# A change to a kernel

A Trainium2 kernel in raw Bass. Each change is traced through the code before it is run; then its result is given, and at the end why.

## The inputs

From the reference program:

~~~python
kernel_name = 'mk_gnn_resnorm_d1_gnn_r32_0fced4'
_drawn_inputs = setup_inputs
def setup_inputs(seed: int=0):
    np.random.seed(seed)
    _w = jnp.asarray
    def _rec_inputs():
        import jax
        import jax.numpy as jnp
        _gk = jax.random.key(seed)
        x = -6.415e-05 + 1 * jax.random.normal(jax.random.fold_in(_gk, 1), (625, 512), jnp.float32)
        _s = jax.random.randint(jax.random.fold_in(_gk, 2), (10000,), 0, 625, jnp.int32)
        _d = jax.random.randint(jax.random.fold_in(_gk, 3), (10000,), 0, 625, jnp.int32)
        _loop = jnp.arange(625, dtype=jnp.int32)
        src = jnp.concatenate([_s, _d, _loop])
        dst = jnp.concatenate([_d, _s, _loop])
        _o = jnp.argsort(dst, stable=True)
        src = src[_o]
        dst = dst[_o]
        edge_type_8 = jax.random.randint(jax.random.fold_in(_gk, 12), (20625,), 0, 8, jnp.int32)
        return (x, src, dst, edge_type_8)
    x, src, dst, edge_type_8 = _rec_inputs()
    def _L0_gnn_setup():
        import jax, jax.numpy as jnp
        import numpy as np
        N = 625
        E = 5000
        D = 512
        R = 8
        key = jax.random.key(seed)
        ks = jax.random.split(key, 8)
        inp = {'input': jax.random.normal(ks[0], (N, D), dtype=jnp.float32), 'heads': jax.random.randint(ks[1], (E,), 0, N), 'tails': jax.random.randint(ks[2], (E,), 0, N), 'rel': jax.random.randint(ks[3], (E,), 0, R), 'W_self': jax.random.normal(ks[4], (D, D), dtype=jnp.float32) * 0.03, 'b_self': jnp.zeros((D,), dtype=jnp.float32), 'W_rel': jax.random.normal(ks[5], (2 * R, D, D), dtype=jnp.float32) * 0.03, 'b_rel': jnp.zeros((2 * R, D), dtype=jnp.float32)}
        return inp
    _L0_gnn_all = _L0_gnn_setup()
    _L0_gnn_in = {k: v for k, v in _L0_gnn_all.items() if k in ('W_self', 'b_self', 'W_rel', 'b_rel')}
    del _L0_gnn_all
    return {'x': x, 'src': src, 'dst': dst, 'edge_type_8': edge_type_8, 'L0_gnn_W_self': _L0_gnn_in['W_self'], 'L0_gnn_b_self': _L0_gnn_in['b_self'], 'L0_gnn_W_rel': _L0_gnn_in['W_rel'], 'L0_gnn_b_rel': _L0_gnn_in['b_rel']}
def setup_inputs(seed=0):
    import zlib
    import numpy as np
    out = dict(_drawn_inputs(seed))
    spreads = {'L0_gnn_b_self': (0.0, 0.379), 'L0_gnn_b_rel': (0.0, 0.1)}
    factors = {}
    for name, (base, spread) in spreads.items():
        noise = np.random.default_rng([zlib.crc32(name.encode()), seed]).standard_normal(out[name].shape)
        drawn = base * np.exp(spread * noise) if base else spread * noise
        out[name] = jnp.asarray(drawn.astype(out[name].dtype))
    for name, factor in factors.items():
        out[name] = (out[name] * factor).astype(out[name].dtype)
    return out
~~~

## The kernel

This version passes the check below. Parts that the changes do not touch are left out, as marked.

~~~python
import concourse.bass as bass
from concourse import mybir
from contextlib import ExitStack
N = 625
D = 512
R = 8
E = 20625
P = 128
NB = (N + P - 1) // P
NP = NB * P
KD = D // P
LASTP = N - (NB - 1) * P
EP = 125
ET = E // EP
CH_T = 11
CHUNKS = 16
CH_E = CH_T * EP
CH_S = CH_E + CH_E % 2
CH_BUF = 8
CH_LAG = 2
NO_BUCKET = 200.0
TS = 3
TW = 210
HALVES = CAP_T = 2
CAP = CAP_T * P
BUCKETS = R * NB * TS
COLS = BUCKETS * HALVES
MAX_ROUNDS = (E + CAP - 1) // CAP
SINGLES = 2 * R
SLOTS = 10
G1 = 2
G2 = 4
RB = 3
BPP = 28
BATCHES = (G2 - G1) * BPP
ET_R = BATCHES * RB
RING_B = 7
B_MADE = [3, 3, 3, 3, 3, 3, 3, 3, 4, 0]
B_USED = [0, 3, 3, 3, 3, 3, 3, 3, 3, 4]
assert sum(B_MADE) == sum(B_USED) == BPP and G1 * CH_BUF == CHUNKS and CH_BUF + CH_LAG == 2 * NB
GPR = SINGLES * NB
UPR = R * NB
X_SCALE = 2.0
W_SCALE = 32.0
H_SCALE = X_SCALE * W_SCALE
EPS = 1e-5
P2 = [("a", s) if s < 10 else (("h", (s - 10) // 2) if s % 2 == 0 else ("a", 10 + (s - 11) // 2))
      for s in range(20)]
P1C = [s - 3 if 3 <= s < 18 else None for s in range(20)]
A_STEPS = [(kind, hb) for hb in range(NB) for kind in ("A01", "A2", "T")]
def build(nc, x, xt, src, dst, et, w_self, b_self, w, b, out):
    f32, f16, i32 = mybir.dt.float32, mybir.dt.float16, mybir.dt.int32
    ALU = mybir.AluOpType
    ACT = mybir.ActivationFunctionType
    AX = mybir.AxisListType
    ds = bass.ds
    key_row = nc.dram_tensor("key_row", (CHUNKS, EP, CH_T), f16, kind="Internal").ap()
    ctx = ExitStack()
    with ctx:
        def sb(name, shape, dt):
            return ctx.enter_context(nc.sbuf_tensor(name, shape, dt))
        def sem(name):
            return ctx.enter_context(nc.semaphore(name))
        Hb = sb("Hb", [P, SLOTS, NB, 2, D], f16)
        def slot_f32(s, parts=P):
            return Hb[0:parts, s, :, :, :].rearrange("p m h d -> p (m h d)").bitcast(f32)
# ... lines 67 to 73 left out
        kbuf = rank_raw[:, 0:CH_BUF * CH_S].rearrange("p (c e) -> p c e", c=CH_BUF)[:, :, 0:CH_E]
        AB = sb("AB", [P, 2, 2, NB * NP], f16)
        A = [AB[:, p, 0, :].rearrange("p (m n) -> p m n", m=NB) for p in range(2)]
        AT = [AB[:, p, 1, :].rearrange("p (m n) -> p m n", m=NB) for p in range(2)]
        AB_flat = AB[:, :, :, :].rearrange("p a b n -> p (a b n)")
        scan = AB_flat[0:BUCKETS, 0:4 * CH_S].bitcast(f32).rearrange("p (c e) -> p c e", c=2)[:, :, 0:CH_E]
        RT_W = 2 * P + COLS
        route = AB_flat[0:EP, 0:RING_B * RB * RT_W].rearrange("p (b t w) -> p b t w", b=RING_B, t=RB)
        XT = sb("XT", [P, KD, 2, NP], f16)
# ... lines 83 to 100 left out
        key = sb("key", [EP, CHUNKS, CH_T], f16)
# ... lines 102 to 107 left out
        thresholds = sb("thresholds", [1, MAX_ROUNDS], f32)
        ident = sb("ident", [P, P], f16)
        ident_f = sb("ident_f", [P, P], f32)
        ones = sb("ones", [P, 2], f16)
        zeros = sb("zeros", [P, P], f16)
        zero_f = sb("zero_f", [P, 1], f32)
        offset = sb("offset", [P, 1], f32)
        carry = sb("carry", [P, 1], f32)
        total = sb("total", [P, 1], f32)
        most = sb("most", [1, 1], f32)
        over = sb("over", [1, MAX_ROUNDS], f32)
        rounds_f = sb("rounds_f", [1, 1], f32)
        rounds_i = sb("rounds_i", [1, 1], i32)
        stats = sb("stats", [P, NB, 6], f32)
        mv = sb("mv", [P, NB, 2], f32)
        sd = sb("sd", [P, NB], f32)
        rstd = sb("rstd", [P, NB], f32)
        bank = [ctx.enter_context(nc.psum_tensor(f"bank{i}", [P, 512], f32)) for i in range(8)]
        b_total, b_rank, b_heads, b_tails = bank[5], bank[6], bank[7], bank[5]
        b_h2, b_a = bank[5], bank[6]
        b_t = bank[7][:, 0:NP // 2].bitcast(f16).rearrange("p (m n) -> p m n", m=NB)
        edges_in = sem("edges_in")
# ... lines 130 to 133 left out
        key_out = sem("key_out")
# ... lines 135 to 144 left out
        key_done = sem("key_done")
# ... lines 146 to 148 left out
        h_lo = sem("h_lo")
        mask_done = sem("mask_done")
        scan_done = sem("scan_done")
        carry_done = sem("carry_done")
        m_done = sem("m_done")
        rank_mm = sem("rank_mm")
        total_done = sem("total_done")
        total_mm = sem("total_mm")
        round_step = sem("round_step")
        rounds_done = sem("rounds_done")
        rounds_read = sem("rounds_read")
        place_step = sem("place_step")
# ... lines 161 to 180 left out
        def gate(e):
            e.sem_inc(gates, 1)
        def rounds_loop(e):
            reg = e.alloc_register("rounds")
            e.reg_mov(reg, 1)
            return reg
        def p2_pairs(k, par):
            return 2 * k + par, (4 * k + 2 * par) % SLOTS
        @block.sync
        def _(sp):
            for k in range(KD):
                sp.dma_start(x_stage[:, k, :], xt[:, k, :]).then_inc(x_in[k], 16)
                sp.dma_start(wf[:, 1, k * D:(k + 1) * D], w_self[:, k * D:(k + 1) * D]).then_inc(x_in[k], 16)
            sp.dma_start(wf[:, 0, :], w[0, :, :]).then_inc(w_in[0], 16)
            sp.dma_start(bself, b_self.to_broadcast([P, D])).then_inc(bself_in, 16)
            reg = rounds_loop(sp)
            def load_w(S, s, slot):
                sp.wait_ge(w_lo, KD * S)
                sp.dma_start(wf[:, slot, :], w[ds(s, 1), :, :].rearrange("a p n -> (a p) n"))\
                    .then_inc(w_in[slot], 16)
            with sp.Fori(0, reg) as rnd:
                with sp.Fori(0, G1) as it:
                    load_w(rnd * SINGLES + it * 2 + 1, it * 2 + 1, 1)
                    load_w(rnd * SINGLES + it * 2 + 2, it * 2 + 2, 0)
                    sp.wait_ge(key_out, 16)
                    sp.wait_ge(out_done, rnd * (16 * NB) + 1)
                    for c in range(CH_BUF):
                        sp.wait_ge(rank_mm, rnd * CHUNKS + it * CH_BUF + c + 1)
                        sp.dma_start(kbuf[:, c, :],
                                     key_row[ds(it * CH_BUF + c, 1), :, :]
                                     .rearrange("c p t -> c (p t)").to_broadcast([BUCKETS, CH_E]))\
                            .then_inc(key_in[c], 16)
                with sp.Fori(G1, R - 1) as it:
                    load_w(rnd * SINGLES + it * 2 + 1, it * 2 + 1, 1)
                    load_w(rnd * SINGLES + it * 2 + 2, it * 2 + 2, 0)
                load_w(rnd * SINGLES + SINGLES - 1, SINGLES - 1, 1)
                load_w(rnd * SINGLES + SINGLES, 0, 0)
                sp.wait_ge(h_mm, rnd * GPR + GPR + NB)
                sp.dma_start(xn[:, 0:NB - 1, :],
                             x[0:(NB - 1) * P, :].rearrange("(m p) d -> p m d", p=P)).then_inc(xn_in, 16)
                sp.dma_start(xn[0:LASTP, NB - 1, :], x[(NB - 1) * P:N, :]).then_inc(xn_in, 16)
                for m in range(NB):
                    sp.wait_ge(o_done, rnd * NB + m + 1)
                    rows = P if m < NB - 1 else LASTP
                    sp.dma_start(out[m * P:m * P + rows, :], o[0:rows, m, :]).then_inc(out_done, 16)
                sp.wait_ge(rounds_done, rnd + 1)
                gate(sp)
                sp.reg_load(reg, rounds_i[0:1, 0:1])
                sp.sem_inc(rounds_read, 1)
                sp.wait_ge(out_done, rnd * (16 * NB) + 16 * NB + 1)
                gate(sp)
        @block.gpsimd
        def _(pool):
            pool.sem_inc(h_lo, 2)
            pool.sem_inc(m_done, 2)
            pool.memset(zero_f[:, :], 0.0).then_inc(const_step, 1)
            pool.memset(key[:, CHUNKS - 1, :], NO_BUCKET).then_inc(pads, 1)
            for a in (head1, tail1):
                pool.memset(a[:, ET:ET_R], 0.0).then_inc(pads, 1)
            pool.sem_inc(out_done, 1)
            iota = nc.gpsimd.iota
            iota(iota0[:, :], [[1, 256]], base=0, channel_multiplier=0,
                 allow_small_or_imprecise_dtypes=True).then_inc(const_done, 1)
            iota(iota1[:, :], [[1, 256]], base=1, channel_multiplier=0,
                 allow_small_or_imprecise_dtypes=True).then_inc(const_done, 1)
            iota(bucket_id[:, :], [[1, 1]], base=0, channel_multiplier=1,
                 allow_small_or_imprecise_dtypes=True).then_inc(const_done, 1)
# ... lines 248 to 259 left out
            def low(n, slot, gg, m):
                pool.wait_ge(h_hi, n + 1)
                nc.gpsimd.tensor_tensor(Hb[:, ds(slot, 1), m, 1, :].rearrange("p a d -> p (a d)"),
                                        t[:, gg % 2, :],
                                        Hb[:, ds(slot, 1), m, 0, :].rearrange("p a d -> p (a d)"),
                                        ALU.subtract).then_inc(h_lo, 1)
            with pool.Fori(0, reg) as rnd:
                with pool.Fori(0, G1) as it:
                    for gg in range(2 * NB):
                        if gg < CH_BUF:
                            pool.wait_ge(scan_done, rnd * CHUNKS + it * CH_BUF + gg + 1)
                            nc.gpsimd.tensor_tensor(kbuf[:, gg, :], scan[:, gg % 2, :], kbuf[:, gg, :],
                                                    ALU.mult).then_inc(m_done, 1)
                        low(rnd * GPR + it * (2 * NB) + gg, it * 2 + gg // NB, gg, gg % NB)
                with pool.Fori(G1, G2) as it:
                    B = 0
                    for gg in range(2 * NB):
                        for _ in range(B_MADE[gg]):
                            pool.wait_ge(route_oh, rnd * BATCHES + it * BPP + (B + 1 - G1 * BPP))
                            j = it * (BPP * RB) + (B * RB - G1 * BPP * RB)
                            nc.gpsimd.tensor_tensor(
# ... lines 281 to 295 left out
        def _(act):
# ... lines 297 to 303 left out
            def split_w(slot, k):
                nc.scalar.activation(whl[:, slot, 0, k * D:(k + 1) * D], wf[:, slot, k * D:(k + 1) * D],
                                     ACT.Copy, scale=W_SCALE).then_inc(w_hi, 1)
# ... lines 307 to 309 left out
                    .then_inc(x_hi, 1)
                nc.scalar.activation(whl[:, 1, 0, k * D:(k + 1) * D], wf[:, 1, k * D:(k + 1) * D], ACT.Copy,
                                     scale=W_SCALE).then_inc(x_hi, 1)
            act.wait_ge(w_in[0], 16)
            for k in range(KD):
                split_w(0, k)
            act.wait_ge(key_done, 1)
            act.dma_start(key_row.rearrange("c p t -> p c t"), key[:, :, :]).then_inc(key_out, 16)
            reg = rounds_loop(act)
            def next_w(S, s, m, slot, k):
                if k == 0:
                    act.wait_ge(w_in[slot], m * 16 + 16)
                    act.wait_ge(h_mm, NB * S)
                split_w(slot, k)
                if k == KD - 1:
                    act.wait_ge(h_t, NB * S)
                    act.dma_start(bias[:, slot, :], b[ds(s, 1), :].to_broadcast([P, D]))\
                        .then_inc(b_in[slot], 16)
            def high(n, slot, gg, m):
                act.wait_ge(h_t, n + NB + 1)
                nc.scalar.activation(Hb[:, ds(slot, 1), m, 0, :].rearrange("p a d -> p (a d)"),
                                     t[:, gg % 2, :], ACT.Copy).then_inc(h_hi, 1)
            def w_turn(rnd, G, gg):
                if gg < KD:
                    next_w(rnd * SINGLES + G * 2 + 1, G * 2 + 1, rnd * R + G, 1, gg)
                if NB <= gg < NB + KD:
                    next_w(rnd * SINGLES + G * 2 + 2, (G * 2 + 2) % SINGLES, rnd * R + G + 1, 0, gg - NB)
            def unit_step(U, kind, hb, par):
                if kind == "A01":
                    act.wait_ge(a_mm, U * 2 + 4)
                    nc.scalar.activation(A[par][:, hb, 0:2 * TW], b_a[:, 0:2 * TW], ACT.Copy)\
                        .then_inc(a_ev, 1)
                if kind == "A2":
                    act.wait_ge(a_mm, U * 2 + 5)
                    nc.scalar.activation(A[par][:, hb, 2 * TW:3 * TW], b_a[:, 0:TW], ACT.Copy)\
                        .then_inc(a_ev, 1)
            with act.Fori(0, reg) as rnd:
                with act.Fori(0, G1) as G:
                    for gg in range(2 * NB):
                        high(rnd * GPR + G * (2 * NB) + gg, G * 2 + gg // NB, gg, gg % NB)
                        w_turn(rnd, G, gg)
                with act.Fori(G1, G2) as G:
                    B = 0
                    for gg in range(2 * NB):
                        for _ in range(B_MADE[gg]):
                            act.wait_ge(route_oh, rnd * BATCHES + G * BPP + (B + 1 - G1 * BPP))
                            for i in range(RB):
                                j = G * (BPP * RB) + (B * RB + i - G1 * BPP * RB)
# ... lines 358 to 360 left out
                            last.then_inc(route_h, 1)
                            B += 1
                        high(rnd * GPR + G * (2 * NB) + gg, G * 2 + gg // NB, gg, gg % NB)
                        w_turn(rnd, G, gg)
                G = G2
                for s in range(20):
                    if s % 2:
                        gg = s // 2
                        high(rnd * GPR + G * 2 * NB + gg, G * 2 + gg // NB, gg, gg % NB)
                        w_turn(rnd, G, gg)
                    if P1C[s] is not None:
                        kind, hb = A_STEPS[P1C[s]]
                        unit_step(rnd * UPR + hb, kind, hb, 0)
                def relation(i, k, par, with_h):
                    for what, j in P2:
                        if what == "a":
                            kind, hb = A_STEPS[j]
                            unit_step(rnd * UPR + (i + 1) * NB + hb, kind, hb, 1 - par)
                        elif with_h:
                            gg = par * NB + j
                            high(rnd * GPR + k * (2 * NB) + SLOTS * NB + gg, k * 2 + par, gg, j)
                            w_turn(rnd, k + SLOTS // 2, gg)
                with act.Fori(0, 3) as k:
                    relation(k * 2, k, 0, True)
                    relation(k * 2 + 1, k, 1, True)
# ... lines 386 to 402 left out
        def _(dve):
# ... lines 404 to 408 left out
            def step(ins):
                steps[0] += 1
                ins.then_inc(small, 1)
                dve.wait_ge(small, steps[0])
            def x_part(k):
                dve.wait_ge(x_hi, 2 * k + 2)
                v.scalar_tensor_tensor(XT[:, k, 1, :], x_stage[:, k, :], X_SCALE, XT[:, k, 0, :],
                                       ALU.mult, ALU.subtract)
                v.scalar_tensor_tensor(whl[:, 1, 1, k * D:(k + 1) * D], wf[:, 1, k * D:(k + 1) * D], W_SCALE,
                                       whl[:, 1, 0, k * D:(k + 1) * D], ALU.mult, ALU.subtract)\
                    .then_inc(x_lo, 1)
            dve.wait_ge(edges_in, 48)
            dve.wait_ge(pads, 3)
            step(v.tensor_scalar(hb_f[:, :], si[:, :], float(P), None, ALU.is_ge))
            for i in range(2, NB):
                step(v.scalar_tensor_tensor(hb_f[:, :], si[:, :], float(P * i), hb_f[:, :], ALU.is_ge, ALU.add))
            step(v.tensor_scalar(ts_f[:, :], di[:, :], float(TW), None, ALU.is_ge))
            step(v.scalar_tensor_tensor(ts_f[:, :], di[:, :], float(2 * TW), ts_f[:, :], ALU.is_ge, ALU.add))
            step(v.scalar_tensor_tensor(tmp_f[:, :], ei[:, :], float(NB * TS), ts_f[:, :], ALU.mult, ALU.add))
            v.scalar_tensor_tensor(key[:, :, :].rearrange("p c t -> p (c t)")[:, 0:ET], hb_f[:, :], float(TS),
                                   tmp_f[:, :], ALU.mult, ALU.add).then_inc(key_done, 1)
            for k in range(KD):
                x_part(k)
            step(v.tensor_scalar(head1[:, 0:ET], si[:, :], 1.0, None, ALU.add))
            step(v.scalar_tensor_tensor(head1[:, 0:ET], hb_f[:, :], -float(P), head1[:, 0:ET], ALU.mult, ALU.add))
            step(v.tensor_scalar(tail1[:, 0:ET], di[:, :], 1.0, None, ALU.add))
            step(v.scalar_tensor_tensor(tail1[:, 0:ET], ts_f[:, :], -float(TW), tail1[:, 0:ET], ALU.mult, ALU.add))
            def split_w(n, slot, k):
                dve.wait_ge(w_hi, n * KD + (k + 1))
                v.scalar_tensor_tensor(whl[:, slot, 1, k * D:(k + 1) * D], wf[:, slot, k * D:(k + 1) * D],
                                       W_SCALE, whl[:, slot, 0, k * D:(k + 1) * D],
                                       ALU.mult, ALU.subtract).then_inc(w_lo, 1)
# ... lines 441 to 452 left out
            def evacuate(rnd, G, gg, source, shift=0):
                n = rnd * GPR + G * (2 * NB) + (gg + shift)
                if gg % NB == 0:
                    m = rnd * R + G + shift // (2 * NB)
                    dve.wait_ge(b_in[gg // NB], m * 16 + 16)
                dve.wait_ge(h_mm, n + NB + 1)
                dve.wait_ge(h_lo, n + 1)
                v.scalar_tensor_tensor(t[:, gg % 2, :], bias[:, gg // NB % 2, :], H_SCALE, source[:, :],
                                       ALU.mult, ALU.add).then_inc(h_t, 1)
            def w_turn(rnd, G, gg):
                if gg < KD:
                    split_w(rnd * SINGLES + G * 2 + 1, 1, gg)
                if NB <= gg < NB + KD:
                    split_w(rnd * SINGLES + G * 2 + 2, 0, gg - NB)
            def count_chunk(rnd, it, c):
                C = rnd * CHUNKS + it * CH_BUF + c
                dve.wait_ge(key_in[c], rnd * (16 * G1) + it * 16 + 16)
                v.tensor_scalar(kbuf[:, c, :], kbuf[:, c, :], bucket_id[0:BUCKETS, :], None, ALU.is_equal)\
                    .then_inc(mask_done, 1)
                dve.wait_ge(mask_done, C + 1)
                dve.wait_ge(m_done, C + 1)
                dve.wait_ge(carry_done, rnd * (CHUNKS + 1) + it * CH_BUF + c + 1)
                v.tensor_tensor_scan(scan[:, c % 2, :], kbuf[:, c, :],
                                     zero_f[0:BUCKETS, :].to_broadcast([BUCKETS, CH_E]),
                                     carry[0:BUCKETS, :], ALU.add, ALU.add).then_inc(scan_done, 1)
                dve.wait_ge(scan_done, C + 1)
                v.tensor_copy(carry[0:BUCKETS, :], scan[:, c % 2, CH_E - 1:CH_E]).then_inc(carry_done, 1)
            def one_hots(U, u_local, par):
                dve.wait_ge(a_mm, U * 2 + 1)
                T = TS * HALVES
                v.tensor_tensor(ohh[:, par, :, :], iota1[:, 0:P].unsqueeze(1).to_broadcast([P, T, P]),
                                edges[:, 0, ds(u_local * T, T)].unsqueeze(2).to_broadcast([P, T, P]),
                                ALU.is_equal)
                for j in range(T):
                    c = u_local * T + j
                    last = v.tensor_scalar(oht[:, par, j, :], iota1[:, 0:TW], edges[:, 1, ds(c, 1)], None,
                                           ALU.is_equal)
                last.then_inc(a_oh, 1)
            def transposes_out(U, hb, par):
                dve.wait_ge(t_mm, U + 1)
                v.tensor_copy(AT[par][:, :, hb * P:(hb + 1) * P], b_t).then_inc(t_ev, 1)
            with dve.Fori(0, reg) as rnd:
                v.tensor_copy(carry[0:BUCKETS, :], offset[0:BUCKETS, :]).then_inc(carry_done, 1)
                with dve.Fori(0, G1) as it:
                    for gg in range(2 * NB):
                        if gg < CH_BUF:
                            count_chunk(rnd, it, gg)
                        evacuate(rnd, it, gg, bank[gg % NB])
                        w_turn(rnd, it, gg)
                dve.wait_ge(carry_done, rnd * (CHUNKS + 1) + CHUNKS + 1)
                v.tensor_tensor(total[0:BUCKETS, :], carry[0:BUCKETS, :], offset[0:BUCKETS, :], ALU.subtract)\
                    .then_inc(total_done, 1)
                dve.wait_ge(total_done, rnd + 1)
                v.tensor_scalar(offset[:, :], offset[:, :], -float(CAP), None, ALU.add).then_inc(round_step, 1)
                dve.wait_ge(rank_mm, rnd * CHUNKS + CHUNKS + CH_BUF)
                v.tensor_scalar(half[:, :], b_rank[0:EP, 0:ET_R], float(P + 1), None, ALU.is_ge)\
                    .then_inc(place_step, 1)
                dve.wait_ge(place_step, rnd * 3 + 1)
                v.scalar_tensor_tensor(lo1[:, :], half[:, :], -float(P), b_rank[0:EP, 0:ET_R], ALU.mult, ALU.add)\
                    .then_inc(place_step, 1)
                v.scalar_tensor_tensor(col[:, :], key[:, :, :].rearrange("p c t -> p (c t)")[:, 0:ET_R], float(HALVES),
                                       half[:, :], ALU.mult, ALU.add).then_inc(place_step, 1)
                dve.wait_ge(total_mm, rnd + 1)
                v.tensor_reduce(most[:, :], b_total[0:1, 0:BUCKETS], AX.X, ALU.max).then_inc(round_step, 1)
                dve.wait_ge(round_step, rnd * 4 + 2)
                v.tensor_scalar(over[:, :], thresholds[:, :], most[0:1, 0:1], None, ALU.is_lt)\
                    .then_inc(round_step, 1)
                dve.wait_ge(round_step, rnd * 4 + 3)
                v.tensor_reduce(rounds_f[:, :], over[:, :], AX.X, ALU.add).then_inc(round_step, 1)
                dve.wait_ge(round_step, rnd * 4 + 4)
                dve.wait_ge(rounds_read, rnd * 4 + 1)
                v.tensor_copy(rounds_i[:, :], rounds_f[:, :]).then_inc(rounds_done, 1)
                dve.wait_ge(place_step, rnd * 3 + 3)
                gate(dve)
                with dve.Fori(G1, G2) as it:
                    B = 0
                    for gg in range(2 * NB):
# ... lines 530 to 539 left out
                                                       ALU.is_equal)
                            last.then_inc(route_oh, 1)
                            B += 1
                        evacuate(rnd, it, gg, bank[gg % NB])
                        w_turn(rnd, it, gg)
                dve.wait_ge(route_mm, rnd * BATCHES + BATCHES + RING_B)
                for p in range(2):
                    v.memset(A[p][:, :, TS * TW:NP], 0.0)
                v.tensor_copy(edges[:, 0, :], b_heads[:, 0:COLS]).then_inc(sorted_done, 1)
                v.tensor_copy(edges[:, 1, :], b_tails[:, 0:COLS]).then_inc(sorted_done, 1)
                dve.wait_ge(sorted_done, rnd * 2 + 2)
                G = G2
                U = rnd * UPR
                one_hots(U, 0, 0)
                one_hots(U + 1, 1, 1)
                for s in range(20):
                    if s % 2:
                        gg = s // 2
                        evacuate(rnd, 0, gg, bank[gg % NB], G * 2 * NB)
# ... lines 559 to 565 left out
                def relation(i, k, par, with_h):
                    u = (i + 1) * NB
                    up = (1 + par) % 2
                    one_hots(rnd * UPR + u, u, up)
                    one_hots(rnd * UPR + u + 1, u + 1, 1 - up)
                    for what, j in P2:
                        if what == "a":
                            kind, hb = A_STEPS[j]
                            if kind == "T":
                                transposes_out(rnd * UPR + u + hb, hb, 1 - par)
                            if kind == "A2" and hb + 2 < NB:
                                one_hots(rnd * UPR + u + hb + 2, u + hb + 2, (up + hb) % 2)
                        elif with_h:
                            gg = par * NB + j
                            evacuate(rnd, k, gg, b_h2, SLOTS * NB)
                            w_turn(rnd, k + SLOTS // 2, gg)
# ... lines 582 to 585 left out
                def messages(m):
                    dve.wait_ge(out_mm, rnd * NB + m + 1)
                    v.tensor_tensor(acc[:, m, :], acc[:, m, :], bank[m][:, :], ALU.add).then_inc(acc_ev, 1)
                def fin(m, n):
                    dve.wait_ge(fin_step, rnd * (5 * NB) + m * 5 + n)
# ... lines 591 to 604 left out
                def normalise(m):
                    rows = P if m < NB - 1 else LASTP
                    dve.wait_ge(sd_first, 1)
                    dve.wait_ge(sd_done, rnd * NB + m + 1)
                    v.reciprocal(rstd[0:rows, m:m + 1], sd[0:rows, m:m + 1]).then_inc(fin_step, 1)
                    fin(m, 5)
                    v.tensor_scalar(o[0:rows, m, :], y[0:rows, m, :], mv[0:rows, m, 0:1],
                                    rstd[0:rows, m:m + 1], ALU.subtract, ALU.mult).then_inc(o_done, 1)
# ... lines 613 to 623 left out
        def _(pe):
# ... lines 625 to 627 left out
            def h_products(dest, m, wslot, part=None):
                mm = []
                for k in range(KD):
                    for xh, wh in ((0, 0), (0, 1), (1, 0)):
                        mm.append((k, xh, wh))
                todo = mm if part is None else mm[part * 6:part * 6 + 6]
                for k, xh, wh in todo:
                    last = nc.tensor.matmul(dest[:, :], XT[:, k, xh, m * P:(m + 1) * P],
                                            whl[:, wslot, wh, k * D:(k + 1) * D],
                                            start=(k, xh, wh) == mm[0], stop=(k, xh, wh) == mm[-1])
                if part != 0:
                    last.then_inc(h_mm, 1)
# ... lines 640 to 650 left out
            def group(n, S, gg, part=None):
                if part != 1:
                    if gg % NB == 0:
                        pe.wait_ge(w_lo, S * KD + 2 * KD)
                    pe.wait_ge(h_t, n + 1)
                h_products(bank[gg % NB], gg % NB, gg // NB, part)
            def unit_step(U, kind, hb, par, up):
                if kind == "A01":
                    pe.wait_ge(a_oh, U + 1)
                    pe.wait_ge(a_ev, U * 2 + 1)
                    for j in range(2 * HALVES):
                        ts = j // HALVES
                        last = nc.tensor.matmul(b_a[:, ts * TW:(ts + 1) * TW], ohh[:, up, j, :], oht[:, up, j, :],
                                                start=j % HALVES == 0, stop=j % HALVES == HALVES - 1)
                    last.then_inc(a_mm, 1)
                if kind == "A2":
                    pe.wait_ge(a_ev, U * 2 + 2)
                    for j in range(2 * HALVES, 3 * HALVES):
                        last = nc.tensor.matmul(b_a[:, 0:TW], ohh[:, up, j, :], oht[:, up, j, :],
                                                start=j % HALVES == 0, stop=j % HALVES == HALVES - 1)
                    last.then_inc(a_mm, 1)
                if kind == "T":
                    pe.wait_ge(a_ev, U * 2 + 3)
                    pe.wait_ge(t_ev, U + 1)
                    for tb in range(NB):
                        last = nc.tensor.transpose(b_t[:, tb, :], A[par][:, hb, tb * P:(tb + 1) * P], ident[:, :])
                    last.then_inc(t_mm, 1)
            with pe.Fori(0, reg) as rnd:
                pe.wait_ge(acc_ev, rnd * NB + 1)
                gate(pe)
                with pe.Fori(0, G1) as it:
                    for gg in range(2 * NB):
                        group(rnd * GPR + it * (2 * NB) + gg, rnd * SINGLES + it * 2 + gg // NB, gg)
                        c = gg - CH_LAG
                        if c < 0:
                            continue
                        pe.wait_ge(m_done, rnd * CHUNKS + it * CH_BUF + c + 3)
                        tiles = kbuf[:, c, :].rearrange("b (p t) -> b t p", t=CH_T)
                        for i in range(CH_T):
                            last = nc.tensor.matmul(b_rank[0:EP, ds(it * (CH_BUF * CH_T) + c * CH_T + i, 1)],
                                                    tiles[:, i, :], ones[0:BUCKETS, 0:1],
                                                    start=True, stop=True)
                        last.then_inc(rank_mm, 1)
                pe.wait_ge(total_done, rnd + 1)
                nc.tensor.matmul(b_total[0:1, 0:BUCKETS], total[0:BUCKETS, :], ident_f[0:BUCKETS, 0:BUCKETS],
                                 start=True, stop=True).then_inc(total_mm, 1)
                pe.wait_ge(round_step, rnd * 4 + 2)
                for dest in (b_heads, b_tails):
                    nc.tensor.matmul(dest[:, 0:COLS], zeros[:, :], whl[:, 0, 0, 0:COLS], start=True, stop=False,
                                     skip_group_check=True)
                with pe.Fori(G1, G2) as it:
                    B = 0
# ... lines 703 to 713 left out
                                                        start=False, stop=False, skip_group_check=True)
                            last.then_inc(route_mm, 1)
                            B += 1
                G = G2
                for s in range(20):
                    gg = s // 2
                    group(rnd * GPR + G * 2 * NB + gg, rnd * SINGLES + G * 2 + gg // NB, gg, s % 2)
                    if P1C[s] is not None:
                        kind, hb = A_STEPS[P1C[s]]
                        unit_step(rnd * UPR + hb, kind, hb, 0, hb % 2)
                pe.wait_ge(h_t, rnd * GPR + SLOTS * NB + NB)
                for m in range(NB):
                    nc.tensor.matmul(bank[m][:, :], zeros[:, :], whl[:, 0, 0, 0:D], start=True, stop=False,
                                     skip_group_check=True)
                def relation(i, k, slot, par, build_next, with_h):
                    up = (1 + par) % 2
                    pe.wait_ge(t_ev, rnd * UPR + (i + 1) * NB + 1)
                    pe.wait_ge(h_lo, rnd * GPR + (i * 2 + 1) * NB + 2)
                    for s, (what, j) in enumerate(P2):
                        if s == 10:
                            pe.wait_ge(h_lo, rnd * GPR + (i * 2 + 2) * NB + 2)
                        d, nb = s // 10, s % 10 // 2
                        lhs = (AT, A)[d][par]
                        for kb in ((0, 1, 2), (3, 4))[s % 2]:
                            for hl in range(2):
                                last = nc.tensor.matmul(
                                    bank[nb][:, :], lhs[:, kb, nb * P:(nb + 1) * P],
                                    Hb[:, ds(slot + d, 1), kb, hl, :].rearrange("p a d -> p (a d)"),
                                    start=False, stop=not build_next and s == 10 + nb * 2 + 1,
                                    skip_group_check=True)
                        if not build_next and s >= 10 and s % 2:
                            last.then_inc(out_mm, 1)
                        if what == "a" and build_next:
                            kind, hb = A_STEPS[j]
                            unit_step(rnd * UPR + (i + 1) * NB + hb, kind, hb, 1 - par, (up + hb) % 2)
                        if what == "h" and with_h:
                            if j == 0:
                                pe.wait_ge(w_lo, rnd * (SINGLES * KD) + k * (2 * KD) + (SLOTS + par + 2) * KD)
                            pe.wait_ge(h_t, rnd * GPR + k * (2 * NB) + (SLOTS * NB + par * NB + j + NB))
                            h_products(b_h2, j, par)
# ... lines 754 to 762 left out
def kernel(**inputs):
# ... lines 764 to 767 left out
    def tiles(a):
        return np.ascontiguousarray(np.asarray(a).reshape(EP, ET))
    def weights(a):
        a = np.asarray(a)
        a = np.swapaxes(a, -1, -2).reshape(*a.shape[:-2], KD, P, D)
        return np.ascontiguousarray(np.swapaxes(a, -2, -3).reshape(*a.shape[:-3], P, KD * D))
# ... lines 774 to 790 left out
    args = [nc.dram_tensor(k, v.shape, mybir.dt.from_np(v.dtype), kind="ExternalInput").ap()
            for k, v in arrays.items()]
    out = nc.dram_tensor("out_dram", (N, D), mybir.dt.float32, kind="ExternalOutput").ap()
# ... lines 794 to 797 left out
~~~

## The check

Each version is built for the chip and then run in the instruction-level simulator with its race detector on. The run must end, and the outputs must be finite and agree with the reference within bounds. A version can fail by a data race, a semaphore race, a deadlock, NaN or inf, wrong values, a read of memory that it has not written, or a refusal by the build. The simulator fills memory that was never written with NaN and refuses most reads of bytes that still belong to an earlier tile.

## Change 1, to the kernel above

~~~diff
--- before.py
+++ after.py
@@ -18,6 +18,7 @@
 CH_S = CH_E + CH_E % 2
 CH_BUF = 8
 CH_LAG = 2
+SCANS = 4
 NO_BUCKET = 200.0
 TS = 3
 TW = 210
@@ -76,7 +77,7 @@
         A = [AB[:, p, 0, :].rearrange("p (m n) -> p m n", m=NB) for p in range(2)]
         AT = [AB[:, p, 1, :].rearrange("p (m n) -> p m n", m=NB) for p in range(2)]
         AB_flat = AB[:, :, :, :].rearrange("p a b n -> p (a b n)")
-        scan = AB_flat[0:BUCKETS, 0:4 * CH_S].bitcast(f32).rearrange("p (c e) -> p c e", c=2)[:, :, 0:CH_E]
+        scan = AB_flat[0:BUCKETS, 0:2 * SCANS * CH_S].bitcast(f32).rearrange("p (c e) -> p c e", c=SCANS)[:, :, 0:CH_E]
         RT_W = 2 * P + COLS
         route = AB_flat[0:EP, 0:RING_B * RB * RT_W].rearrange("p (b t w) -> p b t w", b=RING_B, t=RB)
         XT = sb("XT", [P, KD, 2, NP], f16)
@@ -112,7 +113,6 @@
         zeros = sb("zeros", [P, P], f16)
         zero_f = sb("zero_f", [P, 1], f32)
         offset = sb("offset", [P, 1], f32)
-        carry = sb("carry", [P, 1], f32)
         total = sb("total", [P, 1], f32)
         most = sb("most", [1, 1], f32)
         over = sb("over", [1, MAX_ROUNDS], f32)
@@ -123,7 +123,7 @@
         sd = sb("sd", [P, NB], f32)
         rstd = sb("rstd", [P, NB], f32)
         bank = [ctx.enter_context(nc.psum_tensor(f"bank{i}", [P, 512], f32)) for i in range(8)]
-        b_total, b_rank, b_heads, b_tails = bank[5], bank[6], bank[7], bank[5]
+        b_rank, b_total, b_heads, b_tails = bank[6], bank[6][:, ET_R:ET_R + BUCKETS], bank[7], bank[5]
         b_h2, b_a = bank[5], bank[6]
         b_t = bank[7][:, 0:NP // 2].bitcast(f16).rearrange("p (m n) -> p m n", m=NB)
         edges_in = sem("edges_in")
@@ -149,7 +149,6 @@
         h_lo = sem("h_lo")
         mask_done = sem("mask_done")
         scan_done = sem("scan_done")
-        carry_done = sem("carry_done")
         m_done = sem("m_done")
         rank_mm = sem("rank_mm")
         total_done = sem("total_done")
@@ -184,8 +183,6 @@
             reg = e.alloc_register("rounds")
             e.reg_mov(reg, 1)
             return reg
-        def p2_pairs(k, par):
-            return 2 * k + par, (4 * k + 2 * par) % SLOTS
         @block.sync
         def _(sp):
             for k in range(KD):
@@ -200,8 +197,6 @@
                     .then_inc(w_in[slot], 16)
             with sp.Fori(0, reg) as rnd:
                 with sp.Fori(0, G1) as it:
-                    load_w(rnd * SINGLES + it * 2 + 1, it * 2 + 1, 1)
-                    load_w(rnd * SINGLES + it * 2 + 2, it * 2 + 2, 0)
                     sp.wait_ge(key_out, 16)
                     sp.wait_ge(out_done, rnd * (16 * NB) + 1)
                     for c in range(CH_BUF):
@@ -210,6 +205,9 @@
                                      key_row[ds(it * CH_BUF + c, 1), :, :]
                                      .rearrange("c p t -> c (p t)").to_broadcast([BUCKETS, CH_E]))\
                             .then_inc(key_in[c], 16)
+                        if c == CH_BUF // 2 - 1:
+                            load_w(rnd * SINGLES + it * 2 + 1, it * 2 + 1, 1)
+                    load_w(rnd * SINGLES + it * 2 + 2, it * 2 + 2, 0)
                 with sp.Fori(G1, R - 1) as it:
                     load_w(rnd * SINGLES + it * 2 + 1, it * 2 + 1, 1)
                     load_w(rnd * SINGLES + it * 2 + 2, it * 2 + 2, 0)
@@ -232,7 +230,7 @@
         @block.gpsimd
         def _(pool):
             pool.sem_inc(h_lo, 2)
-            pool.sem_inc(m_done, 2)
+            pool.sem_inc(m_done, SCANS)
             pool.memset(zero_f[:, :], 0.0).then_inc(const_step, 1)
             pool.memset(key[:, CHUNKS - 1, :], NO_BUCKET).then_inc(pads, 1)
             for a in (head1, tail1):
@@ -268,7 +266,7 @@
                     for gg in range(2 * NB):
                         if gg < CH_BUF:
                             pool.wait_ge(scan_done, rnd * CHUNKS + it * CH_BUF + gg + 1)
-                            nc.gpsimd.tensor_tensor(kbuf[:, gg, :], scan[:, gg % 2, :], kbuf[:, gg, :],
+                            nc.gpsimd.tensor_tensor(kbuf[:, gg, :], scan[:, gg % SCANS, :], kbuf[:, gg, :],
                                                     ALU.mult).then_inc(m_done, 1)
                         low(rnd * GPR + it * (2 * NB) + gg, it * 2 + gg // NB, gg, gg % NB)
                 with pool.Fori(G1, G2) as it:
@@ -310,11 +308,12 @@
                     .then_inc(x_hi, 1)
                 nc.scalar.activation(whl[:, 1, 0, k * D:(k + 1) * D], wf[:, 1, k * D:(k + 1) * D], ACT.Copy,
                                      scale=W_SCALE).then_inc(x_hi, 1)
+                if k == 1:
+                    act.wait_ge(key_done, 1)
+                    act.dma_start(key_row.rearrange("c p t -> p c t"), key[:, :, :]).then_inc(key_out, 16)
             act.wait_ge(w_in[0], 16)
             for k in range(KD):
                 split_w(0, k)
-            act.wait_ge(key_done, 1)
-            act.dma_start(key_row.rearrange("c p t -> p c t"), key[:, :, :]).then_inc(key_out, 16)
             reg = rounds_loop(act)
             def next_w(S, s, m, slot, k):
                 if k == 0:
@@ -346,11 +345,12 @@
             with act.Fori(0, reg) as rnd:
                 with act.Fori(0, G1) as G:
                     for gg in range(2 * NB):
+                        w_turn(rnd, G, gg)
                         high(rnd * GPR + G * (2 * NB) + gg, G * 2 + gg // NB, gg, gg % NB)
-                        w_turn(rnd, G, gg)
                 with act.Fori(G1, G2) as G:
                     B = 0
                     for gg in range(2 * NB):
+                        w_turn(rnd, G, gg)
                         for _ in range(B_MADE[gg]):
                             act.wait_ge(route_oh, rnd * BATCHES + G * BPP + (B + 1 - G1 * BPP))
                             for i in range(RB):
@@ -361,13 +361,12 @@
                             last.then_inc(route_h, 1)
                             B += 1
                         high(rnd * GPR + G * (2 * NB) + gg, G * 2 + gg // NB, gg, gg % NB)
-                        w_turn(rnd, G, gg)
                 G = G2
                 for s in range(20):
                     if s % 2:
                         gg = s // 2
+                        w_turn(rnd, G, gg)
                         high(rnd * GPR + G * 2 * NB + gg, G * 2 + gg // NB, gg, gg % NB)
-                        w_turn(rnd, G, gg)
                     if P1C[s] is not None:
                         kind, hb = A_STEPS[P1C[s]]
                         unit_step(rnd * UPR + hb, kind, hb, 0)
@@ -378,8 +377,8 @@
                             unit_step(rnd * UPR + (i + 1) * NB + hb, kind, hb, 1 - par)
                         elif with_h:
                             gg = par * NB + j
+                            w_turn(rnd, k + SLOTS // 2, gg)
                             high(rnd * GPR + k * (2 * NB) + SLOTS * NB + gg, k * 2 + par, gg, j)
-                            w_turn(rnd, k + SLOTS // 2, gg)
                 with act.Fori(0, 3) as k:
                     relation(k * 2, k, 0, True)
                     relation(k * 2 + 1, k, 1, True)
@@ -422,12 +421,13 @@
             step(v.tensor_scalar(hb_f[:, :], si[:, :], float(P), None, ALU.is_ge))
             for i in range(2, NB):
                 step(v.scalar_tensor_tensor(hb_f[:, :], si[:, :], float(P * i), hb_f[:, :], ALU.is_ge, ALU.add))
+            x_part(0)
             step(v.tensor_scalar(ts_f[:, :], di[:, :], float(TW), None, ALU.is_ge))
             step(v.scalar_tensor_tensor(ts_f[:, :], di[:, :], float(2 * TW), ts_f[:, :], ALU.is_ge, ALU.add))
             step(v.scalar_tensor_tensor(tmp_f[:, :], ei[:, :], float(NB * TS), ts_f[:, :], ALU.mult, ALU.add))
             v.scalar_tensor_tensor(key[:, :, :].rearrange("p c t -> p (c t)")[:, 0:ET], hb_f[:, :], float(TS),
                                    tmp_f[:, :], ALU.mult, ALU.add).then_inc(key_done, 1)
-            for k in range(KD):
+            for k in range(1, KD):
                 x_part(k)
             step(v.tensor_scalar(head1[:, 0:ET], si[:, :], 1.0, None, ALU.add))
             step(v.scalar_tensor_tensor(head1[:, 0:ET], hb_f[:, :], -float(P), head1[:, 0:ET], ALU.mult, ALU.add))
@@ -464,19 +464,19 @@
                     split_w(rnd * SINGLES + G * 2 + 1, 1, gg)
                 if NB <= gg < NB + KD:
                     split_w(rnd * SINGLES + G * 2 + 2, 0, gg - NB)
-            def count_chunk(rnd, it, c):
-                C = rnd * CHUNKS + it * CH_BUF + c
+            def mask_chunk(rnd, it, c):
                 dve.wait_ge(key_in[c], rnd * (16 * G1) + it * 16 + 16)
                 v.tensor_scalar(kbuf[:, c, :], kbuf[:, c, :], bucket_id[0:BUCKETS, :], None, ALU.is_equal)\
                     .then_inc(mask_done, 1)
+            def count_chunk(rnd, it, c):
+                C = rnd * CHUNKS + it * CH_BUF + c
                 dve.wait_ge(mask_done, C + 1)
                 dve.wait_ge(m_done, C + 1)
-                dve.wait_ge(carry_done, rnd * (CHUNKS + 1) + it * CH_BUF + c + 1)
-                v.tensor_tensor_scan(scan[:, c % 2, :], kbuf[:, c, :],
+                dve.wait_ge(scan_done, C + rnd + 1)
+                v.tensor_tensor_scan(scan[:, c % SCANS, :], kbuf[:, c, :],
                                      zero_f[0:BUCKETS, :].to_broadcast([BUCKETS, CH_E]),
-                                     carry[0:BUCKETS, :], ALU.add, ALU.add).then_inc(scan_done, 1)
-                dve.wait_ge(scan_done, C + 1)
-                v.tensor_copy(carry[0:BUCKETS, :], scan[:, c % 2, CH_E - 1:CH_E]).then_inc(carry_done, 1)
+                                     scan[:, (c - 1) % SCANS, CH_E - 1:CH_E], ALU.add, ALU.add)\
+                    .then_inc(scan_done, 1)
             def one_hots(U, u_local, par):
                 dve.wait_ge(a_mm, U * 2 + 1)
                 T = TS * HALVES
@@ -492,16 +492,20 @@
                 dve.wait_ge(t_mm, U + 1)
                 v.tensor_copy(AT[par][:, :, hb * P:(hb + 1) * P], b_t).then_inc(t_ev, 1)
             with dve.Fori(0, reg) as rnd:
-                v.tensor_copy(carry[0:BUCKETS, :], offset[0:BUCKETS, :]).then_inc(carry_done, 1)
+                v.tensor_copy(scan[:, SCANS - 1, CH_E - 1:CH_E], offset[0:BUCKETS, :]).then_inc(scan_done, 1)
                 with dve.Fori(0, G1) as it:
+                    mask_chunk(rnd, it, 0)
+                    count_chunk(rnd, it, 0)
                     for gg in range(2 * NB):
-                        if gg < CH_BUF:
-                            count_chunk(rnd, it, gg)
                         evacuate(rnd, it, gg, bank[gg % NB])
+                        if gg + 1 < CH_BUF:
+                            mask_chunk(rnd, it, gg + 1)
                         w_turn(rnd, it, gg)
-                dve.wait_ge(carry_done, rnd * (CHUNKS + 1) + CHUNKS + 1)
-                v.tensor_tensor(total[0:BUCKETS, :], carry[0:BUCKETS, :], offset[0:BUCKETS, :], ALU.subtract)\
-                    .then_inc(total_done, 1)
+                        if gg + 1 < CH_BUF:
+                            count_chunk(rnd, it, gg + 1)
+                dve.wait_ge(scan_done, rnd * (CHUNKS + 1) + CHUNKS + 1)
+                v.tensor_tensor(total[0:BUCKETS, :], scan[:, SCANS - 1, CH_E - 1:CH_E], offset[0:BUCKETS, :],
+                                ALU.subtract).then_inc(total_done, 1)
                 dve.wait_ge(total_done, rnd + 1)
                 v.tensor_scalar(offset[:, :], offset[:, :], -float(CAP), None, ALU.add).then_inc(round_step, 1)
                 dve.wait_ge(rank_mm, rnd * CHUNKS + CHUNKS + CH_BUF)
@@ -512,16 +516,6 @@
                     .then_inc(place_step, 1)
                 v.scalar_tensor_tensor(col[:, :], key[:, :, :].rearrange("p c t -> p (c t)")[:, 0:ET_R], float(HALVES),
                                        half[:, :], ALU.mult, ALU.add).then_inc(place_step, 1)
-                dve.wait_ge(total_mm, rnd + 1)
-                v.tensor_reduce(most[:, :], b_total[0:1, 0:BUCKETS], AX.X, ALU.max).then_inc(round_step, 1)
-                dve.wait_ge(round_step, rnd * 4 + 2)
-                v.tensor_scalar(over[:, :], thresholds[:, :], most[0:1, 0:1], None, ALU.is_lt)\
-                    .then_inc(round_step, 1)
-                dve.wait_ge(round_step, rnd * 4 + 3)
-                v.tensor_reduce(rounds_f[:, :], over[:, :], AX.X, ALU.add).then_inc(round_step, 1)
-                dve.wait_ge(round_step, rnd * 4 + 4)
-                dve.wait_ge(rounds_read, rnd * 4 + 1)
-                v.tensor_copy(rounds_i[:, :], rounds_f[:, :]).then_inc(rounds_done, 1)
                 dve.wait_ge(place_step, rnd * 3 + 3)
                 gate(dve)
                 with dve.Fori(G1, G2) as it:
@@ -540,8 +534,8 @@
                                                        ALU.is_equal)
                             last.then_inc(route_oh, 1)
                             B += 1
+                        w_turn(rnd, it, gg)
                         evacuate(rnd, it, gg, bank[gg % NB])
-                        w_turn(rnd, it, gg)
                 dve.wait_ge(route_mm, rnd * BATCHES + BATCHES + RING_B)
                 for p in range(2):
                     v.memset(A[p][:, :, TS * TW:NP], 0.0)
@@ -552,6 +546,16 @@
                 U = rnd * UPR
                 one_hots(U, 0, 0)
                 one_hots(U + 1, 1, 1)
+                dve.wait_ge(total_mm, rnd + 1)
+                v.tensor_reduce(most[:, :], b_total[0:1, :], AX.X, ALU.max).then_inc(round_step, 1)
+                dve.wait_ge(round_step, rnd * 4 + 2)
+                v.tensor_scalar(over[:, :], thresholds[:, :], most[0:1, 0:1], None, ALU.is_lt)\
+                    .then_inc(round_step, 1)
+                dve.wait_ge(round_step, rnd * 4 + 3)
+                v.tensor_reduce(rounds_f[:, :], over[:, :], AX.X, ALU.add).then_inc(round_step, 1)
+                dve.wait_ge(round_step, rnd * 4 + 4)
+                dve.wait_ge(rounds_read, rnd * 4 + 1)
+                v.tensor_copy(rounds_i[:, :], rounds_f[:, :]).then_inc(rounds_done, 1)
                 for s in range(20):
                     if s % 2:
                         gg = s // 2
@@ -684,17 +688,13 @@
                         c = gg - CH_LAG
                         if c < 0:
                             continue
-                        pe.wait_ge(m_done, rnd * CHUNKS + it * CH_BUF + c + 3)
+                        pe.wait_ge(m_done, rnd * CHUNKS + it * CH_BUF + (c + 1 + SCANS))
                         tiles = kbuf[:, c, :].rearrange("b (p t) -> b t p", t=CH_T)
                         for i in range(CH_T):
                             last = nc.tensor.matmul(b_rank[0:EP, ds(it * (CH_BUF * CH_T) + c * CH_T + i, 1)],
                                                     tiles[:, i, :], ones[0:BUCKETS, 0:1],
                                                     start=True, stop=True)
                         last.then_inc(rank_mm, 1)
-                pe.wait_ge(total_done, rnd + 1)
-                nc.tensor.matmul(b_total[0:1, 0:BUCKETS], total[0:BUCKETS, :], ident_f[0:BUCKETS, 0:BUCKETS],
-                                 start=True, stop=True).then_inc(total_mm, 1)
-                pe.wait_ge(round_step, rnd * 4 + 2)
                 for dest in (b_heads, b_tails):
                     nc.tensor.matmul(dest[:, 0:COLS], zeros[:, :], whl[:, 0, 0, 0:COLS], start=True, stop=False,
                                      skip_group_check=True)
@@ -714,8 +714,14 @@
                                                         start=False, stop=False, skip_group_check=True)
                             last.then_inc(route_mm, 1)
                             B += 1
+                pe.wait_ge(place_step, rnd * 3 + 2)
+                pe.wait_ge(total_done, rnd + 1)
+                nc.tensor.matmul(b_total[0:1, :], total[0:BUCKETS, :], ident_f[0:BUCKETS, 0:BUCKETS],
+                                 start=True, stop=True).then_inc(total_mm, 1)
                 G = G2
                 for s in range(20):
+                    if s == min(s for s in range(20) if P1C[s] is not None):
+                        pe.wait_ge(round_step, rnd * 4 + 2)
                     gg = s // 2
                     group(rnd * GPR + G * 2 * NB + gg, rnd * SINGLES + G * 2 + gg // NB, gg, s % 2)
                     if P1C[s] is not None:
~~~

### Trace

1. Hunks, in order.
- `SCANS = 4`; `scan` becomes a ring of four f32 rows in `AB`.
- `carry` and `carry_done` go; their role moves to the last element of a `scan` row and to `scan_done`.
- `b_total` moves from bank 5 to bank 6, columns `ET_R:ET_R+BUCKETS`.
- `p2_pairs` is deleted.
- SP: the slot 1 weight load follows key load 3, the slot 0 load follows key load 7.
- Pool: `m_done` starts at `SCANS`; the multiply reads `scan[:, gg % SCANS, :]`; its `scan_done` wait is a context line.
- ACT: the `key_row` store moves to k == 1; `w_turn` precedes `high`.
- DVE: `x_part(0)` goes earlier; `count_chunk` is split and chained through `scan`; the rounds arithmetic moves after the first `one_hots`; `w_turn` precedes `evacuate` in the routing loop.
- PE: new `m_done` threshold; the total matmul moves after routing; the `round_step` wait moves into the s loop.

2. Does the ring fit? CH_E = 11*125 = 1375 and CH_S = 1376. The view takes 2*4*1376 = 11008 f16 elements of `AB`, which has 2*2*5*640 = 12800. BUCKETS = 8*5*3 = 120 partitions. It fits.

3. Is `p2_pairs` used anywhere? The printed lines call it nowhere; some lines are left out, so this stays with what is shown.

4. `b_total`: ET_R = 2*28*3 = 168, and 168+120 = 288 columns of 512. Its matmul has start=True in the bank holding `b_rank`. The Trainium skill's PSUM page says such a flag clears bits, not data. PE also waits `place_step, rnd * 3 + 2`, so `half` and `lo1` have finished reading `b_rank`. The third place op reads only `key` and `half`. The first A01 into bank 6 is at s = 3, behind `round_step, rnd * 4 + 2`, which counts the offset update and the `most` reduction, the last read of `b_total`. Closed by that wait. Bank 5 now receives the b_tails zero matmul with no total to protect.

5. Could the moved total matmul deadlock? DVE finishes its routing one-hots, waits `route_mm`, issues two `one_hots`, then waits `total_mm`. PE issues the total after its last route batch and needs `total_done`, incremented before routing. No cycle. `rounds_done` is consumed later, by the loop-end gate.

6. SP order. In it = 0, key loads c = 0..7 need `rank_mm` 1..8. DVE's `rank_mm, rnd * CHUNKS + CHUNKS + CH_BUF` (24 after 16 chunks) puts the starting count at 8, so all pass. In it = 1, load 3 needs 12: chunk 3 of it 0, done by PE at gg = 5. Load 7 needs 16, done at gg = 9. The weights for it = 1 come after those and no earlier trip needs them. Closed.

7. ACT's `key_row` store at k == 1 waits `key_done`. DVE reaches that after `x_part(0)`, which needs `x_hi` 2, both given at ACT's k = 0. Closed. `w_turn` before `high`: at G = 0, gg = 5, `next_w` has S = 2 and needs `h_mm` 10, the five slot 0 groups; these need earlier `h_t`, `w_lo` 8 and, behind the rank matmuls, `m_done` 5 and 6, none of which needs this `w_turn`. At gg = 8 the bias load needs `h_t` 10, evacuation n = 4, whose highs are already issued. DVE's routing `w_turn` needs ACT's `w_hi` of the same gg, which ACT issues first there. Closed.

8. Who increments `scan_done`? Round 0: the seed copy `v.tensor_copy(scan[:, SCANS - 1, CH_E - 1:CH_E], offset...)` makes it 1. Scan 0 waits `C + rnd + 1` = 1, correct, and makes it 2. Scan 1 waits for 2 and makes it 3; scan 15 makes it 17. The total waits `rnd * (CHUNKS + 1) + CHUNKS + 1` = 17, correct. Round 1 starts at 17; its seed makes 18 and its scan 0 waits 16+1+1 = 18. DVE counts consistently: 17 increments a round.

9. Ring reuse on DVE: scan C needs `m_done` C+1 with a start of 4, so C = 4 needs 5, the multiply of chunk 0 that read row 0. PE for chunk c waits c+1+4, the multiply of chunk c. At it = 1, c = 0, the seed row is (-1) % 4 = 3, where chunk 7 wrote. Those agree.

10. Does Pool's wait follow the new count? Its line is still `pool.wait_ge(scan_done, rnd * CHUNKS + it * CH_BUF + gg + 1)`. Round 0, gg = 0: the threshold is 1. Before the change, scan 0 was the first increment. Now the seed copy supplies 1, and scan 0 completes only at 2. At gg = 1 the threshold is 2, met by scan 0 while the multiply reads row 1, written by scan 1. At it = 1, gg = 7 the threshold is 16, one short of the 17 of scan 15. In round 1 the gap becomes two. Every trip is at least one short.

11. Does another line order the multiply after its scan? At gg = 0 the multiply reads `scan[:, 0, :]` and reads and writes `kbuf[:, 0, :]`, with no wait on `mask_done` or `key_in[0]`. DVE after the seed still has `mask_chunk(rnd, 0, 0)`, which waits for the key DMA and rewrites `kbuf[:, 0, :]`, then scan 0, which reads it and writes row 0. Its `m_done` wait of 1 is met by the starting count of 4, so it does not hold for Pool either. The `low` that follows the multiply waits on `h_hi`, but only after it. Lines 248 to 259 of Pool are left out, yet they precede the loop and an entry wait could not cover scan 0, issued after the seed in DVE's own loop, unless they waited, directly or through another engine, on that same scan or on a later compute instruction of DVE. For later gg, `low(gg - 1)` waits `h_hi`, which depends on `evacuate(gg - 1)`, issued before scan gg, so it gives no order there either.

12. Consequence: Pool's multiply runs beside DVE's mask and scan on the same `kbuf` row, Pool writing it while DVE writes and reads it, and Pool reads scan row 0 while DVE writes it. In round 0 row 0 of `scan` has no printed earlier writer, so the values would also be NaN; that is the same event seen through its data. A semaphore race is less apt, since every `scan_done` increment comes from DVE in one chain.

13. Forecast: steps 10 and 11 give a missing order on every schedule from the first chunk. The race detector should report Pool's multiply against DVE's mask or scan first; unwritten memory or NaN in `kbuf` is the second way this same fault could show.

Verdict before the run: it fails with a data race (chance of passing: 3 in 100).

### Result

The version read memory that it had not written, or went out of bounds.

~~~text
RuntimeError: Attempt to read data for sbuf tensor AB (id: 7) accessed memory that's uninitialized
~~~

## Trying a fix

Step 10 found it, with step 12's NaN remark: the uninitialized read in `AB` is Pool's multiply taking `scan[:, 0, :]` at threshold 1, which the seed copy supplies. The threshold must count one seed per round, this round's included, as DVE's own waits do.

~~~diff
--- before.py
+++ after.py
@@ -266,5 +266,5 @@
                     for gg in range(2 * NB):
                         if gg < CH_BUF:
-                            pool.wait_ge(scan_done, rnd * CHUNKS + it * CH_BUF + gg + 1)
+                            pool.wait_ge(scan_done, rnd * (CHUNKS + 1) + it * CH_BUF + gg + 2)
                             nc.gpsimd.tensor_tensor(kbuf[:, gg, :], scan[:, gg % SCANS, :], kbuf[:, gg, :],
                                                     ALU.mult).then_inc(m_done, 1)
~~~

Chunk 0 now waits for 2 and chunk 15 for 17, the values their scans produce; round 1 starts at 19. Scan gg needs only `low` of gg - 3 through `h_lo`, so no cycle appears. The remaining risk is that key loads now precede `load_w` and its `w_lo` wait: should `kbuf` share bytes with startup staging in a left-out line, a hidden race could appear. Chance of passing: 82 in 100.

The patched version passed the check.

The run confirms that the new threshold removes the early read, on the simulator only (the patched version was not run on a chip). It cures the fault; the wait names the scan the multiply reads, so no valid overlap is given up. The result does not show whether round 1 ran. The forecast's "Scan gg needs only `low` of gg - 3 through `h_lo`" leaves out a wait on Pool: `dve.wait_ge(m_done, C + 1)` also requires the multiply of chunk C - 4. Pool issues that multiply before the `low` of gg - 3, so it adds no cycle.

## Why change 1 failed

The rule that decides comes from the code's own count: where no other wait or drain orders the two, a wait must reach the increment of the instruction whose data it guards, or of a later compute instruction of its engine. Before the change the seed raised `carry_done`, so a `scan_done` of 1 meant that scan 0 had finished.

A chip would be harmed (not run): the Trainium skill's architecture page says that engines synchronize only through semaphores, so Pool could multiply stale bytes into `kbuf`.

The trace in hindsight. Steps 10 and 11 had the right numbers. The forecast failed in the ranking, in steps 12 and 13. Step 12 wrote that in round 0 "row 0 of `scan` has no printed earlier writer", then turned this into NaN values; step 13 put the race detector first and called unwritten memory "the second way this same fault could show". The first trip was not followed in time.

The printed order argued otherwise. At count 1 Pool is free to read row 0, while on DVE `mask_chunk(rnd, it, 0)` first waits `key_in[c]` and rewrites 1375 elements, and only then can `tensor_tensor_scan` start to write row 0. The read can therefore meet unwritten bytes in the first trip, and the check refuses such a read directly. The conflict of steps 11 and 12 is real in the failing version, and the patched version removes it with the same threshold.

To carry over. When a change adds an increment, such as a seed copy, to an existing semaphore or takes one away, recount every wait on it, those on other engines included. Where a wait falls short on the first trip, ask whether the early read meets bytes nobody has written before calling it a race.
